# Filler matmuls that keep TensorE busy through the attention phase, with a changed priority in the static schedule

A Trainium2 kernel in raw Bass, reviewed for correctness before it was run.

## The reference

~~~python
import numpy as np
import jax
import jax.numpy as jnp
def _softmax(x, axis=-1):
    return jax.nn.softmax(x, axis=axis)
def _gelu(x):
    return jax.nn.gelu(x, approximate=True)
def _silu(x):
    return jax.nn.silu(x)
def _sigmoid(x):
    return jax.nn.sigmoid(x)
def _layernorm(x, axis=-1, eps=1e-05):
    m = jnp.mean(x, axis=axis, keepdims=True)
    v = jnp.var(x, axis=axis, keepdims=True)
    return (x - m) / jnp.sqrt(v + eps)
def _scatter_add(tgt, idx, src, axis=0):
    return tgt.at[idx].add(src)
def _segment_sum(src, seg, n):
    return jax.ops.segment_sum(src, seg, n)
kernel_name = 'mk_prb_d1_jaxref_r4_c800f6'
def setup_inputs(seed: int=0):
    np.random.seed(seed)
    _w = jnp.asarray
    def _L0_attn_setup():
        import jax, jax.numpy as jnp
        import numpy as np
        B, S, D = (2, 512, 256)
        N_HEADS, N_KV_HEADS = (16, 4)
        HEAD_DIM = D // N_HEADS
        KV_GROUPS = N_HEADS // N_KV_HEADS
        ROPE_BASE = 10000.0
        def _apply_rope(t, cos, sin):
            t1, t2 = jnp.split(t, 2, axis=-1)
            return jnp.concatenate([t1 * cos - t2 * sin, t1 * sin + t2 * cos], axis=-1)
        key = jax.random.key(seed)
        ks = jax.random.split(key, 5)
        s = 0.02
        return {'x': jax.random.normal(ks[0], (B, S, D), dtype=jnp.float32), 'wq': jax.random.normal(ks[1], (D, D), dtype=jnp.float32) * s, 'wk': jax.random.normal(ks[2], (D, N_KV_HEADS * HEAD_DIM), dtype=jnp.float32) * s, 'wv': jax.random.normal(ks[3], (D, N_KV_HEADS * HEAD_DIM), dtype=jnp.float32) * s, 'wo': jax.random.normal(ks[4], (D, D), dtype=jnp.float32) * s}
    _L0_attn_in = _L0_attn_setup()
    def _L0_ffn_setup():
        import jax, jax.numpy as jnp
        import numpy as np
        B, N, D = (4, 512, 256)
        SPARSITY = 0.01
        key = jax.random.key(seed)
        k1, k2, k3 = jax.random.split(key, 3)
        x = jax.random.normal(k1, (B, N, D), dtype=jnp.float32)
        spatial = jax.random.normal(k2, (D, D), dtype=jnp.float32) * 0.02
        freq = jnp.fft.fft(spatial, axis=-1)
        k = int(D * SPARSITY)
        mag = jnp.abs(freq)
        kth = jax.lax.top_k(mag, k)[0][:, -1:]
        w_sparse = jnp.where(mag >= kth, freq, 0.0 + 0j)
        bias = jax.random.normal(k3, (D,), dtype=jnp.float32) * 0.01
        return {'x': x, 'w_freq_real': jnp.real(w_sparse).astype(jnp.float32), 'w_freq_imag': jnp.imag(w_sparse).astype(jnp.float32), 'bias': bias}
    _L0_ffn_in = _L0_ffn_setup()
    _d = {'L0_attn_x': _L0_attn_in['x'], 'L0_attn_wq': _L0_attn_in['wq'], 'L0_attn_wk': _L0_attn_in['wk'], 'L0_attn_wv': _L0_attn_in['wv'], 'L0_attn_wo': _L0_attn_in['wo'], 'L0_ffn_w_freq_real': _L0_ffn_in['w_freq_real'], 'L0_ffn_w_freq_imag': _L0_ffn_in['w_freq_imag'], 'L0_ffn_bias': _L0_ffn_in['bias']}
    _x0 = _d['L0_attn_x']
    _d['L0_attn_x'] = jax.random.normal(jax.random.fold_in(jax.random.key(seed), 1), (2, 2048, 256), dtype=_x0.dtype)
    del _x0
    return _d
def reference(L0_attn_x, L0_attn_wq, L0_attn_wk, L0_attn_wv, L0_attn_wo, L0_ffn_w_freq_real, L0_ffn_w_freq_imag, L0_ffn_bias):
    def _L0_attn_ref(x, wq, wk, wv, wo):
        import jax, jax.numpy as jnp
        import numpy as np
        B, S, D = (2, 512, 256)
        N_HEADS, N_KV_HEADS = (16, 4)
        HEAD_DIM = D // N_HEADS
        KV_GROUPS = N_HEADS // N_KV_HEADS
        ROPE_BASE = 10000.0
        def _apply_rope(t, cos, sin):
            t1, t2 = jnp.split(t, 2, axis=-1)
            return jnp.concatenate([t1 * cos - t2 * sin, t1 * sin + t2 * cos], axis=-1)
        Bx, Sx, Dx = x.shape
        q = (x @ wq).reshape(Bx, Sx, N_HEADS, HEAD_DIM)
        k = (x @ wk).reshape(Bx, Sx, N_KV_HEADS, HEAD_DIM)
        v = (x @ wv).reshape(Bx, Sx, N_KV_HEADS, HEAD_DIM)
        half = HEAD_DIM // 2
        inv_freq = 1.0 / ROPE_BASE ** (jnp.arange(0, half, dtype=jnp.float32) / half)
        pos = jnp.arange(Sx, dtype=jnp.float32)
        ang = pos[:, None] * inv_freq[None, :]
        cos = jnp.cos(ang)[:, None, :]
        sin = jnp.sin(ang)[:, None, :]
        q = _apply_rope(q, cos, sin)
        k = _apply_rope(k, cos, sin)
        k = jnp.broadcast_to(k[:, :, None, :, :], (Bx, Sx, KV_GROUPS, N_KV_HEADS, HEAD_DIM)).reshape(Bx, Sx, N_HEADS, HEAD_DIM)
        v = jnp.broadcast_to(v[:, :, None, :, :], (Bx, Sx, KV_GROUPS, N_KV_HEADS, HEAD_DIM)).reshape(Bx, Sx, N_HEADS, HEAD_DIM)
        scale = 1.0 / jnp.sqrt(jnp.float32(HEAD_DIM))
        scores = jnp.einsum('bshd,bthd->bhst', q, k) * scale
        causal = jnp.tril(jnp.ones((Sx, Sx), dtype=bool))
        scores = jnp.where(causal[None, None, :, :], scores, jnp.float32(-jnp.inf))
        attn = jax.nn.softmax(scores, axis=-1)
        out = jnp.einsum('bhst,bthd->bshd', attn, v).reshape(Bx, Sx, Dx)
        return out @ wo
    def _L0_ffn_ref(x, w_freq_real, w_freq_imag, bias):
        import jax, jax.numpy as jnp
        import numpy as np
        B, N, D = (4, 512, 256)
        SPARSITY = 0.01
        w = jax.lax.complex(w_freq_real, w_freq_imag)
        x_freq = jnp.fft.fft(x, axis=-1)
        y_freq = jnp.einsum('bnd,do->bno', x_freq, w)
        y = jnp.real(jnp.fft.ifft(y_freq, axis=-1))
        return y + bias
    x = L0_attn_x
    xn = _layernorm(x, axis=-1)
    x = x + _L0_attn_ref(xn, L0_attn_wq, L0_attn_wk, L0_attn_wv, L0_attn_wo) + _L0_ffn_ref(xn, L0_ffn_w_freq_real, L0_ffn_w_freq_imag, L0_ffn_bias)
    return x
_drawn_inputs = setup_inputs
def setup_inputs(seed=0):
    import zlib
    import numpy as np
    out = dict(_drawn_inputs(seed))
    spreads = {}
    factors = {'L0_attn_wq': 8.0,
     'L0_attn_wk': 8.0,
     'L0_attn_wv': 8.0,
     'L0_attn_wo': 8.0,
     'L0_ffn_bias': 27.383}
    for name, (base, spread) in spreads.items():
        noise = np.random.default_rng([zlib.crc32(name.encode()), seed]).standard_normal(out[name].shape)
        drawn = base * np.exp(spread * noise) if base else spread * noise
        out[name] = jnp.asarray(drawn.astype(out[name].dtype))
    for name, factor in factors.items():
        out[name] = (out[name] * factor).astype(out[name].dtype)
    return out
~~~

## The kernel before

This version passed the check below.

Parts that the change does not touch are left out, as marked.

~~~python
import concourse.bass as bass
from concourse import mybir
from contextlib import ExitStack
def attention_fourier_block(nc, x, wq, wk, wv, wo, w_re, w_im, bias, dft, rope, out):
    fp32 = mybir.dt.float32
    bf16 = mybir.dt.bfloat16
    f32r = mybir.dt.float32r
    ALU = mybir.AluOpType
    ACT = mybir.ActivationFunctionType
    AX = mybir.AxisListType
    P = 128
    NB, SEQ, D = x.shape
    KV = 4
    HD = wk.shape[1] // KV
    NH = D // HD
    R = NH // KV
    N8 = HD // 2
    KD = KV * HD
    KC = D // P
    CH = 512
    CT = CH // P
    NJ = SEQ // CH
    CHUNKS = NB * NJ
    STEPS = CHUNKS * KV
    BTILES = SEQ // P
    ROWS = 3 * HD
    FULL = ROWS + 2
    HALF = 64
    KS = NJ + 1
    RING = 3
    STATS_AT = 1
    BESIDE = [4, 8, 12, 16] + [20, 24, 28, 32] + [36, 40, 44, 48] + [52, 56, 60, 62] + [66, 70, 74, 78] + [82, 86, 90, 94] + [96, 98, 100, 102] + [106] * 4
    STAGE_FIRST = (16, 17, 18, 19, 20)
    LAG = 2
    DEEP = 3
    VW = 32
    NEG = -1.0e30
    WARM = 44
    EPS = 1e-5
    QC0, KC0, VC0 = 0, D, D + P
    WCOLS = D + P + KD
    BY_HALF = (0, 2, 1, 3)
    USES = (4, 4, 2, 2)
    PART_ROWS = (0, 0, 1)
    KEY_ROWS = (0, 1, 0)
    x_v = x.rearrange("b (t p) d -> p (b t) d", p=P)
    out_v = out.rearrange("b (t p) d -> p (b t) d", p=P)
    scratch = nc.dram_tensor("parts_scratch", [CHUNKS, 2, D + KD, CH], fp32, kind="Internal").ap()
    def units(j):
        found = []
        for i in range(CT):
            part = [(j * i + f, 0, R, None) for f in range(j)]
            part.insert(j // 2, (CT * j + i, i * P, USES[i], i))
            found += part
        return found
    def a_uses(j):
        whole = [((h, h + 2), i, q) for q in range(j) for i in range(CT) for h in range(2)]
        diag = [(range(R), 0, j), (range(R), 1, j)] + [((h, h + 2), i, j) for i in (2, 3) for h in range(2)]
        order, taken = [], 0
        for k, use in enumerate(diag):
            upto = (k + 1) * len(whole) // len(diag)
            order += whole[taken:upto] + [use]
            taken = upto
        return order
    UNITS = [units(n // KV % NJ) for n in range(STEPS)]
    BEGIN = [0]
    for n in range(STEPS):
        BEGIN.append(BEGIN[-1] + len(UNITS[n]))
    TOTAL = BEGIN[STEPS]
    def chunk_begin(cc):
        return BEGIN[KV * cc]
    def where(g):
        n = max(m for m in range(STEPS) if BEGIN[m] <= g)
        return n, g - BEGIN[n]
    A_USES, LAST_OF = [], []
    for n in range(STEPS):
        A_USES += [("a", n, m, use) for m, use in enumerate(a_uses(n // KV % NJ))]
        LAST_OF.append(A_USES[-1])
    OPENING = [("rope", 0, 0), ("rope", 1, 0), ("t", 0, 0), ("t", 0, 1), ("qk", 0), ("qk", 1), ("qk", 2)]
    OPENING += [("rope", m, k) for m in range(2) for k in range(1, NJ)]
    OPENING += [("t", 1, 0), ("t", 1, 1), ("qk", 3), ("qk", 4), ("qk", 5), ("v", 0), ("v", 1)]
    def schedule():
        pe, act, dve, pool, dma = [], 0.0, 0.0, [], []
        now, mode, half = 0.0, "", [0.0, 0.0]
        ring = [0.0] * len(OPENING)
        bank, slots, seq_a = {}, [], []
        exp_at, mask_at, pv_at, copied, shifted = {}, {}, [], [], {}
        next_b, next_v, next_a, a_part = (0, 0), 0, 0, 1
# ... lines 89 to 107 left out
        def run_pool(until):
            nonlocal pool_free
            while pool_jobs:
                at = max(pool_free, min(e[0] for e in pool_jobs))
                if at > until:
                    return
                best = min((e for e in pool_jobs if e[0] <= at), key=lambda e: e[1:3])
                pool_jobs.remove(best)
                job = best[3]
                took = {"mask": 0.7, "n": 5.3, "bias": 2.5, "add": 0.8, "ones": 1.9}.get(job[0], 0.65 if job[0] == "r" and job[2] == 4 else 1.35)
                pool_free = at + took
                pool.append(job)
                pooled[job] = pool_free
# ... lines 121 to 125 left out
                elif job[0] == "r":
# ... lines 127 to 129 left out
                    if step < 5:
                        after = pool_free
                        if step == 3 and m >= 2 and m - 2 in stored:
                            after = max(after, stored[m - 2])
                        add_pool(after, 1.0, ("r", m, step + 1))
                    else:
                        parts_at[m] = pool_free
                        if m + 1 in qc_at and m + 1 not in started:
                            started.add(m + 1)
                            add_pool(max(pool_free, qc_at[m + 1]), 1.0, ("r", m + 1, 0))
# ... lines 140 to 145 left out
        def issue_dma(ready, job):
            nonlocal sp_free, dma_free
            start = max(sp_free, ready + 0.1)
            count = {"shift": 8, "store": 4, "kload": 6, "qload": 6, "out": 1, "x": 1}[job[0]]
            size = {"shift": 0.01, "store": 0.5, "kload": 0.8, "qload": 1.5, "out": 0.25, "x": 0.5}[job[0]]
            sp_free = start + count * (0.62 if job[0] in ("shift", "store") else 0.45)
            dma.append(job)
            if job[0] == "shift":
# ... lines 154 to 163 left out
            elif job[0] == "out":
                outs[job[1], job[2]] = landed
                if job[2] == 1 and job[1] + NJ < CHUNKS:
                    waiting_x.append((landed, job[1] + NJ))
            elif job[0] == "x":
# ... lines 169 to 171 left out
        def run_dma():
            for cc in list(loads):
# ... lines 174 to 182 left out
                if gate <= now:
                    loads.remove(cc)
                    issue_dma(gate, ("kload", cc))
                    issue_dma(gate, ("qload", cc))
            for e in list(waiting_x):
                if e[0] <= now:
                    waiting_x.remove(e)
# ... lines 190 to 250 left out
        def stage_ready():
# ... lines 252 to 254 left out
            if job[0] == "t":
                cc = job[1]
                at = xn_at.get(cc, big)
                if cc >= 3:
                    at = max(at, e3_at.get((cc - 3, 1, 1), big))
            elif job[0] == "qk":
                cc = job[1] // 3
                at = xnT_at.get(cc, big)
                if job[1] >= 5:
                    at = max(at, turned.get(job[1] - 2, big) - 2.0)
            else:
                cc = job[1]
                at = xnT_at[cc]
                if cc >= KS:
                    at = max(at, pv_at[chunk_begin(NJ) - 1] if len(pv_at) >= chunk_begin(NJ) else big)
            return max(at, bank_ready())
        def back_ready():
            if not back:
# ... lines 273 to 277 left out
            if job[0] == "e2":
                return max(normed.get((cc, h), big), bank_ready())
            return max(on_at.get((cc, h), big), bank_ready())
        def do_b():
            nonlocal next_b
            g, k = next_b
            n, u = where(g)
            _, s0, count, diag = UNITS[n][u]
            hp, w = R // count, CH - s0
            end = rows(k % 2 if count == R else k, hp * max(0.19, w * 0.00046), b_ready())
            pe.append(("b", g, k))
            ready = pv_at[g - DEEP] if k == 0 and g >= DEEP else 0.0
            take(("s", g, k), on_act(end, 0.097 + 0.000833 * hp * w, ready))
            if k == count - 1:
                exp_at[g] = act + 0.1
                if diag is not None:
# ... lines 294 to 297 left out
        def do_a():
            nonlocal next_a, a_part, dve
            use = A_USES[next_a]
            _, n, m, (heads, i, q) = use
            diag = q == n // KV % NJ
            w = (i + 1) * P if diag else CH
            per = len(heads) // 2
            end = rows(a_part, per * max(0.19, w * 0.00046) + (0.08 if diag else 0.0), a_ready())
            pe.append(("a", len(slots), a_part))
# ... lines 307 to 318 left out
        def do_v():
# ... lines 320 to 323 left out
            end = full("values", 2 * max(0.1, w * 0.00088), v_ready())
            pe.append(("pv", g))
            pv_at.append(end)
            next_v += 1
            if u == len(UNITS[n]) - 1:
                copied.append(on_act(end, 0.53))
        def do_stage():
# ... lines 331 to 341 left out
            elif job[0] == "qk":
                m = job[1]
                take(job, on_act(end, 0.53, turned.get(m - 2, 0.0) if m >= 5 else 0.0))
                qc_at[m] = act + 0.1
                if m - 1 in parts_at or m == 3:
                    started.add(m)
                    add_pool(act + 0.1, 1.0, ("r", m, 0))
            else:
                take(job, on_act(end, 0.32))
        def do_back():
# ... lines 352 to 362 left out
                take(job, on_act(full("full", 0.45, ready), 0.53))
                on_at[cc, h] = act + 0.1
            else:
                end = full("full", 1.8, ready)
                take(job, on_act(end, 0.32, adds.get((cc, h - 1, job[3]) if h else (cc - 1, 1, job[3]), 0.0)))
                e3_at[cc, h, job[3]] = end
                add_pool(act + 0.1, 0.7, ("add", cc, h, job[3]))
        add_pool(-4.0, 1.0, ("r", 5, 0))
        add_pool(0.0, 2.5, ("bias", 1))
        for slot in range(2, KS):
            for t in range(2):
                add_pool(0.0, 2.0, ("ones", slot, t))
        while next_v < TOTAL or back:
            run_pool(now)
            run_dma()
            ready = {"a": a_ready(), "b": b_ready(), "v": v_ready(), "s": stage_ready(), "e": back_ready()}
            soon = now + 0.05
            choice = None
            step = min(where(min(next_b[0], TOTAL - 1))[0], STEPS - 1)
            first_s = step in STAGE_FIRST and ready["s"] <= soon
            aside = "s" if first_s else ("e" if ready["e"] <= soon else ("s" if ready["s"] <= soon else None))
            if aside and beside >= BESIDE[step] and min(ready["a"], ready["b"], ready["v"]) < big:
                aside = None
            if a_part == 0:
                choice = "a" if not (ready["b"] <= soon and pe[-1][0] != "b") else "b"
            elif aside and pe[-1][0] == "pv" and now - aside_at > 2.5 and act - now > 0.5:
                choice = aside
            elif ready["b"] <= soon and act - now < 1.2:
                choice = "b"
            elif ready["a"] <= soon and dve - now < 1.4:
                choice = "a"
            elif ready["v"] <= soon:
                choice = "v"
            elif aside:
                choice = aside
            elif ready["a"] <= soon:
                choice = "a"
            elif ready["b"] <= soon:
                choice = "b"
            else:
                first = min(ready.values())
                assert first < big, (ready, next_b, next_v, next_a, stage[:1], back[:1])
                choice = min(("a", "b", "v"), key=lambda k: ready[k])
                if ready[choice] > first + 1.0 and (beside < BESIDE[step] or ready[choice] == big):
                    choice = min(ready, key=lambda k: ready[k])
            if choice in ("s", "e"):
                aside_at = now
                beside += 1
            {"a": do_a, "b": do_b, "v": do_v, "s": do_stage, "e": do_back}[choice]()
        now += 1000.0
        run_pool(now)
        return pe, pool, dma, bank, seq_a
    PE_ORDER, POOL_ORDER, DMA_ORDER, BANK, SEQ_A = schedule()
    for k, job in enumerate(OPENING):
        BANK[job] = k
    LAST_USE = [SEQ_A.index(use) for use in LAST_OF]
    ROOTS_JOB = ("b", BEGIN[STATS_AT + 2], 0)
    ROOTS_BACK = next(job[1] for job in PE_ORDER[PE_ORDER.index(ROOTS_JOB):] if job[0] == "a") + 2
    ACT_ORDER, waiting = [], []
    for job in PE_ORDER:
        if job[0] == "pv":
            n, u = where(job[1])
            if u == 0:
                ACT_ORDER += waiting
                waiting = []
            if u == len(UNITS[n]) - 1:
                waiting.append(("sums", n))
        elif job[0] == "e":
            ACT_ORDER += waiting
            waiting = []
        elif job[0] != "a":
            ACT_ORDER.append(job)
            if job[0] == "b":
                ACT_ORDER += waiting
                waiting = []
    ACT_ORDER += waiting
    def back_job(e):
        return SEQ_A.index(("e", e // 2, e % 2))
    def last_bank(g):
        n, u = where(g)
        return BANK["s", g, UNITS[n][u][2] - 1]
    def diag_of(g):
        n, u = where(g)
        return UNITS[n][u][3]
    ctx = ExitStack()
    with ctx:
        def sb(name, shape, dt):
            return ctx.enter_context(nc.sbuf_tensor(name, shape, dt))
        def pb(name, shape, dt):
            return ctx.enter_context(nc.psum_tensor(name, shape, dt))
        def sem(name):
            return ctx.enter_context(nc.semaphore(name))
        x_sb = sb("x_sb", [P, NJ * CT, D], fp32)
        q_st = sb("q_st", [P, 2 * KV, 2, CH], f32r)
        k_st = sb("k_st", [P, KS, KV, CH], f32r)
        v_sb = sb("v_sb", [P, KS * CT, KV, VW], fp32)
        prob_sb = sb("prob_sb", [P, DEEP * R * CH], fp32)
        prob = prob_sb[:, :].rearrange("p (u r s) -> p u r s", u=DEEP, r=R)
        oraw_sb = sb("oraw_sb", [P, 2 * KV * CH], fp32)
        oraw = oraw_sb[:, :].rearrange("p (n s) -> p n s", s=CH)
        x_two = oraw_sb[:, :].rearrange("p (t n) -> p t n", n=D)
        dft_sb = prob_sb[:, 0:1024].rearrange("p (m c n) -> p m c n", m=2, c=KC)
        wf = prob_sb[:, 1024:2560].rearrange("p (m c n) -> p m c n", m=3, c=KC)
        tT = prob_sb[:, 2560:3584].rearrange("p (m c n) -> p m c n", m=2, c=KC)
# ... lines 467 to 500 left out
        rl = sb("rl", [P, 2, NH], fp32)
        psA = pb("psA", [P, 4, 512], fp32)
        psS = pb("psS", [P, RING, 512], fp32)
        psO = pb("psO", [P, 512], fp32)
        S = {name: sem(name) for name in (
            "wqk_in", "wv_in", "rope_in", "rest_in", "dft_in", "bias_in", "wo_in", "x_two_in",
# ... lines 507 to 519 left out
        def tile_of(m, t):
            return rep_first[:, m, t] if t < CT else (rep_cos, rep_sin)[m][:, t - CT]
        def slot_of(cc):
            return cc % KS
        def xt(cc, i):
            return cc % NJ * CT + i
        def key_slot(n, tile):
            return slot_of(n // KV // NJ * NJ + tile // CT)
        def block_cols(m):
            return slice(KC0, KC0 + P) if m % 3 == 0 else slice(QC0 + (m % 3 - 1) * P, QC0 + (m % 3) * P)
        FIRST = (0, 1, 3, 4)
# ... lines 531 to 538 left out
        def _(sp):
            def store(m):
                if m in FIRST:
                    sp.wait_ge(S["first_parts"], 2 * FIRST.index(m) + 2)
                else:
                    sp.wait_ge(S["parts_done"], 2 * turned_by_pool(m) + 2)
                cc = m // 3
                w = KV if m % 3 == 0 else 2 * KV
                at = D if m % 3 == 0 else (m % 3 - 1) * P
                for half in range(2):
                    for part in range(2):
                        rows = scratch[cc, part, at:at + w * HD, :].rearrange("(h m n) s -> m h n s", m=2, n=N8)
                        sp.dma_start(rows[half], parts[half * HALF:half * HALF + w * N8, m % 2, part, :].bitcast(fp32)).then_inc(stored[m % 2], 16)
            def load_k(cc):
                sp.wait_ge(stored[3 * cc % 2], 16 * (stores_before(3 * cc) + 4))
                sp.wait_ge(S["ones_ready"], 2 * (slot_of(cc) + 1))
                if cc >= KS:
                    sp.wait_ge(S["pv_done"], chunk_begin(NJ))
                for t in range(2):
                    for row, part in enumerate(KEY_ROWS):
                        sp.dma_start(k_st[t * HALF + row * HD:t * HALF + (row + 1) * HD, slot_of(cc), :, :].bitcast(fp32),
                                     scratch[cc, part, D:D + KD, :].rearrange("(g d) s -> d g s", g=KV)).then_inc(k_in[cc % 2], 16)
            def load_q(cc, t):
                m = 3 * cc + 1 + t
                sp.wait_ge(stored[m % 2], 16 * (stores_before(m) + 4))
                if cc >= 2:
                    sp.wait_ge(S["pv_done"], chunk_begin(cc - 1))
                for row, part in enumerate(PART_ROWS):
                    slot = cc % 2 * KV
                    sp.dma_start(q_st[t * HALF + row * HD:t * HALF + (row + 1) * HD, slot:slot + KV, :, :].rearrange("d g r s -> d (g r) s").bitcast(fp32),
                                 scratch[cc, part, t * P:(t + 1) * P, :].rearrange("(h d) s -> d h s", d=HD)).then_inc(q_in[cc % 2], 16)
            def load_shift(n):
# ... lines 571 to 622 left out
        def _(pool):
            def half(t):
                return slice(t * HALF, (t + 1) * HALF)
            def ones_rows(slot, t):
                nc.gpsimd.memset(k_st[t * HALF + 32:(t + 1) * HALF, slot, :, :].bitcast(fp32), -1.0).then_inc(S["ones_ready"], 1)
                pool.wait_ge(S["ones_ready"], 2 * slot + t + 1)
            nc.gpsimd.memset(ident[:, :], 0.0).then_inc(S["ident_ready"], 1)
# ... lines 630 to 757 left out
        def _(act):
            def tables(m, k):
# ... lines 760 to 762 left out
                if k == 0:
                    nc.scalar.activation(to[:, 0:CH], bank, ACT.Copy).then_inc(S["bank_free"], 1)
                else:
                    rest = to[:, CH:SEQ].rearrange("p (s t) -> p t s", t=BTILES - CT)[:, (k - 1) * CT:k * CT, :]
                    bank = bank.rearrange("p (t s) -> p t s", t=CT)
                    if m == 0:
                        nc.scalar.activation(rest, bank, ACT.Copy).then_inc(S["bank_free"], 1)
                    else:
                        nc.scalar.activation(rest[0:HALF], bank[0:HALF], ACT.Copy)
                        nc.scalar.activation(rest[HALF:P], bank[HALF:P], ACT.Copy, scale=-1.0).then_inc(S["bank_free"], 1)
            def copy_xnT(cc, c):
                act.wait_ge(S["bank_full"], BANK["t", cc, c] + 1)
# ... lines 775 to 777 left out
            def copy_qk(m):
                act.wait_ge(S["bank_full"], BANK["qk", m] + 1)
                if m - 2 in FIRST:
                    act.wait_ge(S["first_turn"], 3 * FIRST.index(m - 2) + 3)
                elif m >= 2:
                    act.wait_ge(S["turn_done"], 4 * turned_by_pool(m - 2) + 3)
# ... lines 784 to 806 left out
            def exps(g, k):
# ... lines 808 to 811 left out
                if k == 0 and g >= DEEP:
                    act.wait_ge(S["pv_done"], g - DEEP + 1)
                act.wait_ge(S["bank_full"], bank + 1)
                r0 = BY_HALF[k] if hp == 1 else k * hp
                nc.scalar.activation(prob[:, g % DEEP, r0:r0 + hp, s0:CH],
                                     psS[:, bank % RING, 0:hp * w].rearrange("p (h s) -> p h s", h=hp), ACT.Exp).then_inc(S["bank_free"], 1)
            def copy_sums(n):
                act.wait_ge(S["pv_done"], BEGIN[n + 1])
                if n >= 2 * KV:
                    act.wait_ge(S["a_full"], back_job(2 * (n // KV - 2) + 1) + 1)
                if n == 0:
                    act.wait_ge(S["bn_ready"], CHUNKS * CT)
                nc.scalar.activation(oraw[:, n % (2 * KV), :], psO[:, :], ACT.Copy).then_inc(S["o_copied"], 1)
            def copy_first(m, c):
                act.wait_ge(S["dft_first"], 2 * m + c + 1)
# ... lines 827 to 851 left out
            for c in range(KC):
                act.wait_ge(S["dft_second"], c + 1)
                nc.scalar.activation(m_sb[:, c, :], psA[:, c, 0:D], ACT.Copy).then_inc(S["m_copied"], 1)
            for job in ACT_ORDER:
                if job == ROOTS_JOB:
# ... lines 857 to 872 left out
        def _(dve):
# ... lines 874 to 918 left out
            def reduce(v):
# ... lines 920 to 926 left out
                if q == j:
                    w = (i + 1) * P
                    to = pmax[:, heads[0]:heads[-1] + 1:heads[1] - heads[0], i, q].rearrange("p (o h) -> p o h", h=per)
                    nc.vector.reduce_max(to, psA[:, two:two + 2, 0:per * w].rearrange("p o (h s) -> p o h s", h=per), AX.X).then_inc(S["a_free"], 1)
                else:
                    nc.vector.reduce_max(pmax[:, heads[0]:heads[0] + 3:2, i, q], psA[:, two:two + 2, :], AX.X).then_inc(S["a_free"], 1)
            def shift(n, v):
                j = n // KV % NJ
# ... lines 935 to 949 left out
            def normalise_out(v):
                _, cc, h = SEQ_A[v]
                e = 2 * cc + h
                two = 2 * (v % 2)
                dve.wait_ge(S["a_full"], v + 1)
                o = psA[:, two:two + 2, :].rearrange("p i (g w) -> p i g w", w=VW)
                if e > 0:
                    dve.wait_ge(S["a_free"], back_job(e - 1) + 1)
# ... lines 958 to 961 left out
                for i in range(2):
                    o = psA[:, two + i, :].rearrange("p (g r w) -> p g r w", g=KV, r=R)
                    nc.vector.tensor_tensor(o_n[:, i, :].rearrange("p (r g d) -> p g r d", r=R, g=KV), o[:, :, :, 0:HD],
                                            rl[:, i, :].rearrange("p (g r o) -> p g r o", g=KV, o=1).broadcast_to([P, KV, R, HD]),
                                            ALU.mult).then_inc(S["o_normed"] if i == 0 else S["a_free"], 1)
            def spread(m):
                source = rope_sb[:, m, 0:CT, :].rearrange("p t (o n) -> p t o n", o=1).broadcast_to([P, CT, P // N8 // 2, N8])
                for h in range(2):
                    to = rep_first[:, m, :, h * N8:(h + 1) * N8, :]
                    if m == 1 and h == 1:
                        nc.vector.tensor_scalar(to, source, -1.0, None, ALU.mult).then_inc(S["rep_ready"], 1)
                    else:
# ... lines 974 to 983 left out
            for c in range(KC):
                for m in range(2):
                    for twice in range(2):
                        at = KC0 + m * HALF + twice * 32
                        nc.vector.tensor_copy(w_sb[:, c, at:at + 32].rearrange("p (g n) -> p g n", g=KV),
                                              wk_raw[:, c, :].rearrange("p (g m n) -> p m g n", m=2, n=N8)[:, m]).then_inc(S["w_ready"], 1)
            newton(0, CT, 0)
# ... lines 991 to 1010 left out
            newton(2 * CT, BTILES, 2)
            for v in range(len(SEQ_A)):
                if v == ROOTS_BACK:
                    newton(BTILES, CHUNKS * CT, 3)
                if SEQ_A[v][0] == "e":
                    normalise_out(v)
                else:
                    reduce(v)
                    if v in LAST_USE:
                        n = LAST_USE.index(v)
                        shift(n, v)
                        if n == STATS_AT:
                            moments(BTILES, CHUNKS * CT, 3)
        @block.tensor
        def _(pe):
            mm = nc.tensor.matmul
            def bank_of(job):
                at = BANK[job]
                if at >= RING:
                    pe.wait_ge(S["bank_free"], at - RING + 1)
                return psS[:, at % RING, :]
            def slot_free(v):
                if v >= 2:
# ... lines 1034 to 1037 left out
            def tables(m, k):
                bank = bank_of(("rope", m, k))
                for i in range(CT):
                    last = nc.tensor.transpose(bank[:, i * P:(i + 1) * P], tile_of(m, k * CT + i).rearrange("p h n -> p (h n)"), ident[:, :])
                last.then_inc(S["bank_full"], 1)
            def to_xnT(cc, c):
                if cc < 2:
                    pe.wait_ge(S["xn_first"], CT * (cc + 1))
                else:
                    pe.wait_ge(S["xn_ready"], CT * (cc - 1))
                bank = bank_of(("t", cc, c))
                for i in range(CT):
                    last = nc.tensor.transpose(bank[:, i * P:(i + 1) * P], xn[:, i, c * P:(c + 1) * P], ident[:, :])
                last.then_inc(S["bank_full"], 1)
            def project_qk(m):
                cc = m // 3
                pe.wait_ge(S["bank_free"], BANK["t", cc, 1] + 1)
                bank = bank_of(("qk", m))
                for c in range(KC):
                    last = mm(bank, w_sb[:, c, block_cols(m)], xnT[:, cc % 3, c, :], start=(c == 0), stop=(c == KC - 1))
                last.then_inc(S["bank_full"], 1)
            def project_v(cc):
                bank = bank_of(("v", cc))
                for i in range(CT):
                    for c in range(KC):
                        last = mm(bank[:, i * KD:(i + 1) * KD], xnT[:, cc % 3, c, i * P:(i + 1) * P], w_sb[:, c, VC0:VC0 + KD], start=(c == 0), stop=(c == KC - 1))
                last.then_inc(S["bank_full"], 1)
            def a_use(v, o):
                _, n, m, (heads, i, q) = SEQ_A[v]
                cc, g = n // KV, n % KV
                j = cc % NJ
                per = len(heads) // 2
                w = (i + 1) * P if q == j else CH
                if m == 0 and g == 0 and o == 1:
                    pe.wait_ge(q_in[cc % 2], 96 * (cc // 2 + 1))
                    pe.wait_ge(k_in[cc % 2], 96 * (cc // 2 + 1))
                two = slot_free(v)
                bank = psA[:, two + o, :]
                lo = (heads[o * per] // 2) * HALF
                for k in range(per):
                    last = mm(bank[:, k * w:(k + 1) * w], q_st[lo:lo + ROWS, n % (2 * KV), heads[o * per + k] % 2, i * P:(i + 1) * P],
                              k_st[lo:lo + ROWS, slot_of(cc - j + q), g, 0:w], start=(k == 0), stop=q != j)
                if q == j:
                    for h in range(2):
                        to = bank[:, 0:per * w].rearrange("p (k s) -> p k s", k=per)[:, :, w - P + h * HALF:w - P + (h + 1) * HALF]
                        last = mm(to, mask_l[lo:lo + HALF, h, :], mask_r[lo:lo + HALF, h:h + 1, :].broadcast_to([HALF, per, HALF]), start=False, stop=h == 1)
                if o == 0:
                    last.then_inc(S["a_full"], 1)
            def o_back(v):
                _, cc, h = SEQ_A[v]
                pe.wait_ge(S["o_copied"], KV * (cc + 1))
                two = slot_free(v)
                for i in range(2):
                    for g in range(KV):
                        last = nc.tensor.transpose(psA[:, two + i, g * P:(g + 1) * P], oraw[:, cc % 2 * KV + g, (2 * h + i) * P:(2 * h + i + 1) * P], ident[:, :])
                last.then_inc(S["a_full"], 1)
            def on_back(cc, h):
                pe.wait_ge(S["o_normed"], 2 * cc + h + 1)
                pe.wait_ge(S["a_free"], back_job(2 * cc + h) + 1)
                bank = bank_of(("e2", cc, h))
                for i in range(2):
                    for c in range(KC):
                        last = nc.tensor.transpose(bank[:, (i * KC + c) * P:(i * KC + c + 1) * P], o_n[:, i, c * P:(c + 1) * P], ident[:, :])
                last.then_inc(S["bank_full"], 1)
            def project_out(cc, h, i):
                pe.wait_ge(S["bank_free"], BANK["e2", cc, h] + 1)
                bank = bank_of(("e3", cc, h, i))
                t = 2 * h + i
                for c in range(KC):
                    mm(bank[:, 0:D], xnT[:, cc % 3, c, t * P:(t + 1) * P], m_sb[:, c, :], start=(c == 0), stop=False)
                for c in range(KC):
                    last = mm(bank[:, 0:D], o_nT[:, i, c * P:(c + 1) * P], wo_sb[:, c, :], start=False, stop=(c == KC - 1))
                last.then_inc(S["bank_full"], 1)
            def scores(g, k):
                n, u = where(g)
                tile, s0, count, _ = UNITS[n][u]
                kv, hp, w = n % KV, R // count, CH - s0
                if u == 0 and k == 0:
                    pe.wait_ge(shift_in[n % 2], 32 * CT * (n // 2 + 1))
                bank = bank_of(("s", g, k))
                for h in range(hp):
                    r = BY_HALF[k] if hp == 1 else k * hp + h
                    lo = (r // 2) * HALF
                    last = mm(bank[:, h * w:(h + 1) * w], k_st[lo:lo + FULL, key_slot(n, tile), kv, tile % CT * P:(tile % CT + 1) * P],
                              q_st[lo:lo + FULL, n % (2 * KV), r % 2, s0:CH], start=True, stop=True)
                last.then_inc(S["bank_full"], 1)
            def values(g):
                n, u = where(g)
                tile, s0, _, diag = UNITS[n][u]
                if u == 0 and n > 0:
                    pe.wait_ge(S["o_copied"], n)
                if diag is not None:
                    pe.wait_ge(S["diag_masked"], diags_upto(g) + 1)
                else:
                    pe.wait_ge(S["bank_free"], last_bank(g) + 1)
                for r in range(R):
                    last = mm(psO[32 * r:32 * r + VW, s0:CH], v_sb[:, key_slot(n, tile) * CT + tile % CT, n % KV, :], prob[:, g % DEEP, r, s0:CH],
                              start=(u == 0), stop=(u == len(UNITS[n]) - 1), tile_position=(0, 32 * r))
                last.then_inc(S["pv_done"], 1)
            def dft_first(m):
                for c in range(KC):
                    for k, (w, f) in enumerate((((0, 0), (1, 1)), ((1, 0), (2, 1)))[m]):
                        for d in range(KC):
                            last = mm(psA[:, 2 * m + c, 0:D], wf[:, w, d, c * P:(c + 1) * P], dft_sb[:, f, d, :],
                                      start=(k == 0 and d == 0), stop=(k == 1 and d == KC - 1))
                    last.then_inc(S["dft_first"], 1)
            pe.wait_ge(S["ident_ready"], 2)
            for _ in range(WARM):
                mm(psO[:, 0:P], ident[:, :], ident[:, :], start=True, stop=True)
            pe.wait_ge(S["rep_ready"], 4)
            tables(0, 0)
            tables(1, 0)
            to_xnT(0, 0)
            to_xnT(0, 1)
# ... lines 1152 to 1154 left out
            project_qk(1)
            project_qk(2)
            pe.wait_ge(S["rest_ready"], 2)
            for m in range(2):
                for k in range(1, NJ):
                    tables(m, k)
            to_xnT(1, 0)
            to_xnT(1, 1)
            project_qk(3)
            project_qk(4)
            project_qk(5)
            pe.wait_ge(S["dft_in"], 48)
            pe.wait_ge(S["negated"], 1)
            dft_first(0)
            dft_first(1)
            pe.wait_ge(S["wv_in"], 16)
            project_v(0)
            project_v(1)
            pe.wait_ge(S["t_copied"], 4)
            for c in range(KC):
                for m in range(2):
                    for d in range(KC):
                        last = mm(psA[:, c, 0:D], tT[:, m, d, c * P:(c + 1) * P], dft_sb[:, m, d, :],
                                  start=(m == 0 and d == 0), stop=(m == 1 and d == KC - 1))
                last.then_inc(S["dft_second"], 1)
            pe.wait_ge(S["const_ready"], 16)
            pe.wait_ge(S["wo_in"], 16)
            for job in PE_ORDER:
                if job[0] == "b":
                    scores(job[1], job[2])
                elif job[0] == "a":
                    a_use(job[1], job[2])
                elif job[0] == "pv":
                    values(job[1])
                elif job[0] == "t":
                    to_xnT(job[1], job[2])
                elif job[0] == "qk":
                    project_qk(job[1])
                elif job[0] == "v":
                    project_v(job[1])
                elif job[0] == "e":
                    o_back(job[1])
                elif job[0] == "e2":
                    on_back(job[1], job[2])
                else:
                    project_out(job[1], job[2], job[3])
_INS = ["L0_attn_x", "L0_attn_wq", "L0_attn_wk", "L0_attn_wv", "L0_attn_wo",
        "L0_ffn_w_freq_real", "L0_ffn_w_freq_imag", "L0_ffn_bias"]
def kernel(**inputs):
    import numpy as _np
    import concourse.bacc as _bacc
    from concourse import mybir as _mybir
    from concourse.bass_utils import run_bass_kernel_spmd as _run
    nc = _bacc.Bacc("TRN2", target_bir_lowering=False, num_devices=1)
    arrays, args = {}, []
    def give(name, a):
        arrays[name] = a
        args.append(nc.dram_tensor(name, a.shape, _mybir.dt.from_np(a.dtype), kind="ExternalInput").ap())
    for name in _INS:
        give(f"in_{name}", _np.ascontiguousarray(inputs[name]))
    N = 256
# ... lines 1216 to 1220 left out
    out = nc.dram_tensor("out_0", (2, 2048, 256), _mybir.dt.float32, kind="ExternalOutput").ap()
# ... lines 1222 to 1225 left out
~~~

## The change

The change aims to keep the PE array clock at its full rate where TensorE would otherwise wait for the row-maximum shift or for the softmax. It lengthens the warm-up from 44 to 62 matmuls. It also issues discarded q·k products into PSUM that is not in use: `psO` during step 0, the next ring bank of `psS` before selected later steps, and `psA` bank 0 during the last step. The scheduler now tries a row-maximum job ("a") before a score job ("b"), so VectorE is fed earlier.

~~~diff
--- before.py
+++ after.py
@@ -34,9 +34,10 @@
     LAG = 2
     DEEP = 3
     VW = 32
     NEG = -1.0e30
-    WARM = 44
+    WARM = 62
+    SPARE = 2
     EPS = 1e-5
     QC0, KC0, VC0 = 0, D, D + P
     WCOLS = D + P + KD
     BY_HALF = (0, 2, 1, 3)
@@ -386,12 +387,12 @@
             if a_part == 0:
                 choice = "a" if not (ready["b"] <= soon and pe[-1][0] != "b") else "b"
             elif aside and pe[-1][0] == "pv" and now - aside_at > 2.5 and act - now > 0.5:
                 choice = aside
+            elif ready["a"] <= soon and dve - now < 1.4:
+                choice = "a"
             elif ready["b"] <= soon and act - now < 1.2:
                 choice = "b"
-            elif ready["a"] <= soon and dve - now < 1.4:
-                choice = "a"
             elif ready["v"] <= soon:
                 choice = "v"
             elif aside:
                 choice = aside
@@ -435,8 +436,18 @@
             if job[0] == "b":
                 ACT_ORDER += waiting
                 waiting = []
     ACT_ORDER += waiting
+    ring_job = {}
+    for k, job in reversed(list(enumerate(PE_ORDER))):
+        ring_job[k] = ring_job.get(k + 1) if job[0] in ("a", "pv", "e") else ((("s",) + job[1:]) if job[0] == "b" else job)
+    SPARE_AT = {}
+    for n in range(KV, STEPS):
+        if n % KV == 0 or n // KV % NJ == 0:
+            first = PE_ORDER.index(("b", BEGIN[n], 0))
+            for k in range(PE_ORDER.index(("a", LAST_USE[n], 1)), first):
+                if PE_ORDER[k][0] == "a" and PE_ORDER[k][2] == 1:
+                    SPARE_AT[k] = ring_job[k]
     def back_job(e):
         return SEQ_A.index(("e", e // 2, e % 2))
     def last_bank(g):
         n, u = where(g)
@@ -1061,8 +1072,12 @@
                 for i in range(CT):
                     for c in range(KC):
                         last = mm(bank[:, i * KD:(i + 1) * KD], xnT[:, cc % 3, c, i * P:(i + 1) * P], w_sb[:, c, VC0:VC0 + KD], start=(c == 0), stop=(c == KC - 1))
                 last.then_inc(S["bank_full"], 1)
+            def spare(bank, v, count):
+                _, n, m, (heads, i, q) = SEQ_A[v]
+                for _ in range(count):
+                    mm(bank, q_st[0:ROWS, n % (2 * KV), 0, 0:P], k_st[0:ROWS, slot_of(n // KV - n // KV % NJ + q), n % KV, :], start=True, stop=True)
             def a_use(v, o):
                 _, n, m, (heads, i, q) = SEQ_A[v]
                 cc, g = n // KV, n % KV
                 j = cc % NJ
@@ -1082,8 +1097,10 @@
                         to = bank[:, 0:per * w].rearrange("p (k s) -> p k s", k=per)[:, :, w - P + h * HALF:w - P + (h + 1) * HALF]
                         last = mm(to, mask_l[lo:lo + HALF, h, :], mask_r[lo:lo + HALF, h:h + 1, :].broadcast_to([HALF, per, HALF]), start=False, stop=h == 1)
                 if o == 0:
                     last.then_inc(S["a_full"], 1)
+                    if n == 0:
+                        spare(psO[:, :], v, SPARE)
             def o_back(v):
                 _, cc, h = SEQ_A[v]
                 pe.wait_ge(S["o_copied"], KV * (cc + 1))
                 two = slot_free(v)
@@ -1120,8 +1137,10 @@
                     lo = (r // 2) * HALF
                     last = mm(bank[:, h * w:(h + 1) * w], k_st[lo:lo + FULL, key_slot(n, tile), kv, tile % CT * P:(tile % CT + 1) * P],
                               q_st[lo:lo + FULL, n % (2 * KV), r % 2, s0:CH], start=True, stop=True)
                 last.then_inc(S["bank_full"], 1)
+                if n == STEPS - 1:
+                    spare(psA[:, 0, :], LAST_USE[n], 1)
             def values(g):
                 n, u = where(g)
                 tile, s0, _, diag = UNITS[n][u]
                 if u == 0 and n > 0:
@@ -1178,13 +1197,15 @@
                                   start=(m == 0 and d == 0), stop=(m == 1 and d == KC - 1))
                 last.then_inc(S["dft_second"], 1)
             pe.wait_ge(S["const_ready"], 16)
             pe.wait_ge(S["wo_in"], 16)
-            for job in PE_ORDER:
+            for at, job in enumerate(PE_ORDER):
                 if job[0] == "b":
                     scores(job[1], job[2])
                 elif job[0] == "a":
                     a_use(job[1], job[2])
+                    if at in SPARE_AT:
+                        spare(bank_of(SPARE_AT[at]), job[1], SPARE)
                 elif job[0] == "pv":
                     values(job[1])
                 elif job[0] == "t":
                     to_xnT(job[1], job[2])
~~~

## The check

The check is the build for the chip, then a run in the instruction-level simulator with its race detector on. The run must end, and the outputs must be finite and agree with the reference within bounds. The ways it can end:

A. it passes
B. a data race: two accesses to the same memory (SBUF, PSUM or DRAM) that nothing orders, a PSUM bank conflict among them
C. a semaphore race: a wait that different increments can meet, or an increment or clear that is not ordered with a wait and can change what the wait sees
D. deadlock or hang: instructions wait on each other for ever, whether the build finds the cycle, the simulator stops, or the run times out
E. NaN or inf turns up in an output or on the way
F. wrong values: finite, but they differ from the reference by more than the check allows
G. a read of memory that was never written or still holds another tile's data, or an access out of bounds
H. the build refuses the kernel: no space, an operand or instruction that the hardware rules do not allow, or a check of the builder such as low-precision accumulation
I. the chip stops the program with an error

## The review, before the run

**Ring-bank fillers (`SPARE_AT`).** `ring_job[k]` names the next job in PE order that takes a `psS` bank; "a", "pv" and "e" are skipped. The filler gets its bank through `bank_of`, which waits `S["bank_free"] >= at - RING + 1`. ScalarE has therefore finished the bank's previous content. The real job follows on the same engine and starts its own groups, so filler data is never consumed. `bank_full` is not incremented, so ring counts are unchanged. Selected steps are 4, 8, 12, 16–20, 24 and 28, and each has a later "b", so no `None` job arises.

**Deadlock from the earlier wait.** PE now waits for ring job J−3 at an "a", before any "pv" or "e" lying between that "a" and J. A cycle could arise if ScalarE's J−3 depended on one of those. `exps` waits for `pv` g−3, but `do_b` indexes `pv_at[g - DEEP]`, so that `pv` was emitted before the score. `copy_sums` enters `ACT_ORDER` only after its last `pv`. Its wait on `back_job` two chunks earlier should be met long before. No cycle found.

**`psO` during step 0.** Fillers run only when `n == 0`, after part `o == 0`. Step 0 scores need step 0's shift, which needs all those uses, so every filler precedes the first `values`. That `values` uses `start=(u == 0)` over all 512 columns in each quadrant. ScalarE's visible read of `psO` waits for `pv_done`. Safe.

**`psA` bank 0 during step 31.** There is no `slot_free` wait, so the ordering must come from elsewhere. The first score waits on `shift_in`; that DMA follows VectorE's `shift(31)`, after the last reduction. Output transposes for chunk 6 become available after step 27. There are 36 stage and 64 back jobs, 100 in all, under the `BESIDE` limit of 106, so they should fall in steps 28–29. Chunk 7's transposes need `o_copied >= 32`, after all scores. Safe if that estimate holds.

**Filler operands.** `q_st[0:48, n % 8, 0, 0:128]` and `k_st[0:48, slot, n % 4, :]` give [128, 512], one bank. The first use of a chunk runs `o == 1` first and waits for 96 on both `q_in` and `k_in`: six DMAs of 16 each. All 48 rows and 512 columns are then written. The shift rows 48–49 are not read.

**Operand reuse.** `load_q` waits for `pv_done` of the chunk two back; `load_k` for slots used again waits for `chunk_begin(NJ)`. Fillers precede those `values` on PE, so the loads cannot overtake them.

**Row groups.** A filler uses rows 0–47. The next score may use rows 64–113 into the same bank, directly after it. The Trainium skill's PSUM page warns that different row tiles writing one bank and quadrant at once can collide. Existing code keeps each score bank in one half of the array. This is a chip concern; an in-order PE model would order the two writes.

**Schedule swap.** Trying "a" first moves the positions of `ROOTS_BACK`, pool jobs and loads. Semaphores still guard the data of the existing jobs, so for them the exposure is a cycle or a failed schedule assertion. VectorE work per step, roughly 9.8j+7 µs, is no smaller than ScalarE's roughly 8.4j+6, so "a" should not get two steps ahead. The newton step at `ROOTS_BACK` still needs only earlier reductions and the ScalarE roots. Parts of the readiness functions are not shown.

**Numerics.** Filler products are finite and discarded; the softmax arithmetic is unchanged.

The least trusted place is the reordered schedule around `ROOTS_BACK` and the pool queue, followed by the two-half writes into one ring bank.

A 0.75, B 0.08, C 0.02, D 0.09, E 0.01, F 0.02, G 0.01, H 0.02, I 0.00

Forecast: A

## The result

The version failed with a data race.

~~~text
PsumBankConflict: PSUM bank conflict (core 0): PE WRITE(psS) and the earlier PE WRITE(psS) both use PSUM bank 6, partitions 0-31, and nothing orders them: the earlier instruction is PE instruction #2626 and engine PE is only synchronized with PE instructions through #2612. PSUM collision: two Tensor Engine matmuls from different row tiles (stationary operands at SBUF partitions 0 and 64, tiling mode 64x128) write the same PSUM bank quadrant (partitions 0-127 and 0-127) without ordering. The PE array runs different row tiles of one tiling mode concurrently; on trn2 this is NRT error 1004 (PSUM_COLLISION) at 4 or more fp32 columns per matmul and silently wrong sums at 1-2 columns. Order the two with a semaphore wait, or put them on different banks. (neuron-cc's scheduler fences such pairs, in a pass concourse does not run; Tile serializes the accesses to each PSUM bank.)
Prior Instruction I-10457 :  PE Matmult out=[dt.float32@psS_set+1024:[[1536, 128], [1, 512]]] in=[dt.float32r@k_st_set+8192:[[10240, 48], [1, 512]], dt.float32r@q_st_set:[[8192, 48], [1, 128]]] start_tensor_calc=True stop_tensor_calc=True tile_size=(64, 128) tile_position=(0, 0) 
Current Instruction I-10459 :  PE Matmult wait:S[bank_free]>=570 out=[dt.float32@psS_set+1024:[[1536, 128], [1, 512]]] in=[dt.float32r@q_st_set+530944:[[8192, 50], [1, 512]], dt.float32r@k_st_set+660736:[[10240, 50], [1, 128]]] start_tensor_calc=True stop_tensor_calc=True tile_size=(64, 128) tile_position=(64, 0)  update:S[bank_full]++1
~~~

## The repair

A later version passed the same check. Against the failing version:

~~~diff
--- before.py
+++ after.py
@@ -1067,22 +1067,24 @@
                 for c in range(KC):
                     last = mm(bank, w_sb[:, c, block_cols(m)], xnT[:, cc % 3, c, :], start=(c == 0), stop=(c == KC - 1))
                 last.then_inc(S["bank_full"], 1)
             def project_v(cc):
                 bank = bank_of(("v", cc))
                 for i in range(CT):
                     for c in range(KC):
                         last = mm(bank[:, i * KD:(i + 1) * KD], xnT[:, cc % 3, c, i * P:(i + 1) * P], w_sb[:, c, VC0:VC0 + KD], start=(c == 0), stop=(c == KC - 1))
                 last.then_inc(S["bank_full"], 1)
-            def spare(bank, v, count):
+            def half_of(job):
+                return HALF * (job[2] % 2) if job[0] == "s" else 0
+            def spare(bank, v, lo, count):
                 _, n, m, (heads, i, q) = SEQ_A[v]
                 for _ in range(count):
-                    mm(bank, q_st[0:ROWS, n % (2 * KV), 0, 0:P], k_st[0:ROWS, slot_of(n // KV - n // KV % NJ + q), n % KV, :], start=True, stop=True)
+                    mm(bank, q_st[lo:lo + ROWS, n % (2 * KV), 0, 0:P], k_st[lo:lo + ROWS, slot_of(n // KV - n // KV % NJ + q), n % KV, :], start=True, stop=True)
             def a_use(v, o):
                 _, n, m, (heads, i, q) = SEQ_A[v]
                 cc, g = n // KV, n % KV
                 j = cc % NJ
                 per = len(heads) // 2
                 w = (i + 1) * P if q == j else CH
                 if m == 0 and g == 0 and o == 1:
                     pe.wait_ge(q_in[cc % 2], 96 * (cc // 2 + 1))
                     pe.wait_ge(k_in[cc % 2], 96 * (cc // 2 + 1))
@@ -1093,19 +1095,19 @@
                     last = mm(bank[:, k * w:(k + 1) * w], q_st[lo:lo + ROWS, n % (2 * KV), heads[o * per + k] % 2, i * P:(i + 1) * P],
                               k_st[lo:lo + ROWS, slot_of(cc - j + q), g, 0:w], start=(k == 0), stop=q != j)
                 if q == j:
                     for h in range(2):
                         to = bank[:, 0:per * w].rearrange("p (k s) -> p k s", k=per)[:, :, w - P + h * HALF:w - P + (h + 1) * HALF]
                         last = mm(to, mask_l[lo:lo + HALF, h, :], mask_r[lo:lo + HALF, h:h + 1, :].broadcast_to([HALF, per, HALF]), start=False, stop=h == 1)
                 if o == 0:
                     last.then_inc(S["a_full"], 1)
                     if n == 0:
-                        spare(psO[:, :], v, SPARE)
+                        spare(psO[:, :], v, 0, SPARE)
             def o_back(v):
                 _, cc, h = SEQ_A[v]
                 pe.wait_ge(S["o_copied"], KV * (cc + 1))
                 two = slot_free(v)
                 for i in range(2):
                     for g in range(KV):
                         last = nc.tensor.transpose(psA[:, two + i, g * P:(g + 1) * P], oraw[:, cc % 2 * KV + g, (2 * h + i) * P:(2 * h + i + 1) * P], ident[:, :])
                 last.then_inc(S["a_full"], 1)
             def on_back(cc, h):
@@ -1133,19 +1135,19 @@
                     pe.wait_ge(shift_in[n % 2], 32 * CT * (n // 2 + 1))
                 bank = bank_of(("s", g, k))
                 for h in range(hp):
                     r = BY_HALF[k] if hp == 1 else k * hp + h
                     lo = (r // 2) * HALF
                     last = mm(bank[:, h * w:(h + 1) * w], k_st[lo:lo + FULL, key_slot(n, tile), kv, tile % CT * P:(tile % CT + 1) * P],
                               q_st[lo:lo + FULL, n % (2 * KV), r % 2, s0:CH], start=True, stop=True)
                 last.then_inc(S["bank_full"], 1)
                 if n == STEPS - 1:
-                    spare(psA[:, 0, :], LAST_USE[n], 1)
+                    spare(psA[:, 0, :], LAST_USE[n], 0, 1)
             def values(g):
                 n, u = where(g)
                 tile, s0, _, diag = UNITS[n][u]
                 if u == 0 and n > 0:
                     pe.wait_ge(S["o_copied"], n)
                 if diag is not None:
                     pe.wait_ge(S["diag_masked"], diags_upto(g) + 1)
                 else:
                     pe.wait_ge(S["bank_free"], last_bank(g) + 1)
@@ -1198,19 +1200,19 @@
                 last.then_inc(S["dft_second"], 1)
             pe.wait_ge(S["const_ready"], 16)
             pe.wait_ge(S["wo_in"], 16)
             for at, job in enumerate(PE_ORDER):
                 if job[0] == "b":
                     scores(job[1], job[2])
                 elif job[0] == "a":
                     a_use(job[1], job[2])
                     if at in SPARE_AT:
-                        spare(bank_of(SPARE_AT[at]), job[1], SPARE)
+                        spare(bank_of(SPARE_AT[at]), job[1], half_of(SPARE_AT[at]), SPARE)
                 elif job[0] == "pv":
                     values(job[1])
                 elif job[0] == "t":
                     to_xnT(job[1], job[2])
                 elif job[0] == "qk":
                     project_qk(job[1])
                 elif job[0] == "v":
                     project_v(job[1])
                 elif job[0] == "e":
~~~

## Why

The fault is the pairing of two lines. The filler always takes its stationary operand from partition 0: `mm(bank, q_st[0:ROWS, ...], k_st[0:ROWS, ...], start=True, stop=True)`. A score takes its own from `lo = (r // 2) * HALF`, which is 0 or 64. `spare(bank_of(SPARE_AT[at]), job[1], SPARE)` puts the filler into the very bank that the next ring job will write. When that job is a score with `lo` = 64, two row tiles, (0, 0) and (64, 0) in tiling mode 64x128, write one bank with only PE program order between them.

The message can be decoded.

- **Bank.** `psS_set+1024` is ring bank 2. `psA` has four banks and the message names PSUM bank 6, so `psS` holds banks 4 to 6.
- **Score.** It reads 50 rows (`FULL`). The `q_st` offset is 530944 = 64 * 8192 + 6656, and 6656 is slot 6, `r % 2` = 1. So `n % 8` = 6 and `r` = 3. The `k_st` offset is 660736 = 64 * 10240 + 5376, which is slot 2, kv head 2, tile column 2. With 512 columns written, only step 14 fits: step 30 reaches slot 2 only through a diagonal tile with `s0` = 256. The unit is off the diagonal, so `hp` = 1, and `BY_HALF[k]` = 3 gives `k` = 3.
- **Filler.** It reads 48 rows (`ROWS`) from partition 0, `q_st` slot 0, `k_st` slot 4 and head 0. Because it precedes a score of step 14, it belongs to step 16.

The score waits for `bank_free` >= 570, so its ring number is 570 + 3 − 1 = 572, and 572 % 3 = 2. The filler takes the bank through `bank_of` for the same job, so its threshold is the same 570. That count is reached when ScalarE frees job 569. It says nothing about the filler, which increments no semaphore and which no engine reads. PE is known to be complete only through #2612, and the filler is #2626.

The version before had no such pair. All matmuls of one score job stay in one half, and two jobs in one ring bank are separated by `bank_full`, ScalarE's read and `bank_free`.

The repair adds `half_of(job)`, which returns `HALF * (job[2] % 2)` for a score and 0 otherwise, and the filler slices `lo:lo + ROWS`. The parity is right for both unit shapes. With `hp` = 1, `BY_HALF` (0, 2, 1, 3) gives `lo` 0, 64, 0, 64. With `hp` = 2, `k` = 0 covers heads 0 and 1, and `k` = 1 covers heads 2 and 3. Filler and score now share a row tile. This removes the condition itself instead of hiding it from the check.

The calls for `psO` and `psA` only gain a literal 0, which keeps their behaviour. `WARM`, `SPARE` and the swapped priority stay as they were in the version that passes, so none of them had to change.

The evidence does not settle whether fillers before this one also preceded scores at partition 64, nor whether the swapped priority placed a `k` = 3 score there. No run with only the fillers or only the swap is shown.

## On a chip

It would very likely do harm on a chip too. The Trainium skill's PSUM page records that two TensorE writes from different row tiles of one tiling mode into one bank and quadrant raise error 1004 at four or more fp32 columns per matmul, and these write 512. The kernel was not run on a chip.

## The review in hindsight

The review named the cause and chose another letter. Under "Row groups" it says a filler uses rows 0–47 and that the next score "may use rows 64–113 into the same bank, directly after it", and it recalls the collision rule. The step that went wrong is "This is a chip concern; an in-order PE model would order the two writes."

That assumed, without checking, that the race detector treats PE program order as an order between row tiles. The check's own list puts "a PSUM bank conflict among them" under B, so the documented conflict should have weighed far more than 0.08.

The "may" could also have been narrowed from the code. Any score with odd `k` has `lo` = 64: with `hp` = 1 because `BY_HALF` is (0, 2, 1, 3), and with `hp` = 2 because `k` = 1 covers heads 2 and 3. The filler's slice is fixed at `0:ROWS`, and `bank_of` gives filler and score one and the same `bank_free` threshold. What remained open was whether some selected place has a score with odd `k` as its next ring job, and with ten selected steps that was likely. The earlier line "The real job follows on the same engine" also relied on program order alone to keep the two writes apart.

## What to carry to other kernels

When discarded or filler matmuls are added to a PSUM bank, compare the start partition of their stationary operand with that of the matmuls just before and just after them in that bank. Program order on TensorE does not order different row tiles of one tiling mode. A wait that was already satisfied before the filler does not order it either. Ways to remove this conflict include the same row tile (the repair here), different banks, or a wait on a semaphore that the filler matmul itself increments; each still has to be checked against the other users of the bank.
